# A change to a kernel

A Trainium2 kernel in raw Bass. Each change is traced through the code before it is run; then its result is given, and at the end why.

## The inputs

From the reference program:

~~~python
kernel_name = 'mk_conv_seq_d4_conv_nchw64_578b1a'
~~~

The reference program's inputs, by name, type and shape:

~~~text
x: float32 [4, 64, 64, 64]
L0_conv_dwh_w: float32 [64, 1, 3, 1]
L0_conv_dwh_b: float32 [64]
L0_conv_dww_w: float32 [64, 1, 1, 3]
L0_conv_dww_b: float32 [64]
L0_conv_conv_w: float32 [64, 64, 1, 1]
L0_conv_conv_b: float32 [64]
L0_conv_bn_g: float32 [64]
L0_conv_bn_b: float32 [64]
L0_conv_bn_m: float32 [64]
L0_conv_bn_v: float32 [64]
L0_conv_ln_g: float32 [64]
L0_conv_ln_b: float32 [64]
L0_conv_in_proj_w: float32 [256, 64]
L0_conv_convd_w: float32 [128, 1, 4]
L0_conv_convd_b: float32 [128]
L0_conv_x_proj_w: float32 [36, 128]
L0_conv_dt_proj_w: float32 [128, 4]
L0_conv_dt_proj_b: float32 [128]
L0_conv_A_log: float32 [128, 16]
L0_conv_Dp: float32 [128]
L0_conv_out_proj_w: float32 [64, 128]
L1_conv_hd_w: float32 [96, 64]
L1_conv_hm_in_w: float32 [384, 96]
L1_conv_hm_conv_w: float32 [192, 1, 4]
L1_conv_hm_conv_b: float32 [192]
L1_conv_hm_xproj_w: float32 [198, 192]
L1_conv_hm_dproj_w: float32 [192, 6]
L1_conv_hm_dproj_b: float32 [192]
L1_conv_hm_A_log: float32 [192, 96]
L1_conv_hm_D: float32 [192]
L1_conv_hm_out_w: float32 [96, 192]
L1_conv_hu_w: float32 [64, 96]
L1_conv_hn_gamma: float32 [64]
L1_conv_hn_beta: float32 [64]
L1_conv_hn_mean: float32 [64]
L1_conv_hn_var: float32 [64]
L1_conv_wd_w: float32 [96, 64]
L1_conv_wm_in_w: float32 [384, 96]
L1_conv_wm_conv_w: float32 [192, 1, 4]
L1_conv_wm_conv_b: float32 [192]
L1_conv_wm_xproj_w: float32 [198, 192]
L1_conv_wm_dproj_w: float32 [192, 6]
L1_conv_wm_dproj_b: float32 [192]
L1_conv_wm_A_log: float32 [192, 96]
L1_conv_wm_D: float32 [192]
L1_conv_wm_out_w: float32 [96, 192]
L1_conv_wu_w: float32 [64, 96]
L1_conv_wn_gamma: float32 [64]
L1_conv_wn_beta: float32 [64]
L1_conv_wn_mean: float32 [64]
L1_conv_wn_var: float32 [64]
L2_conv_w1: float32 [32, 64, 3, 3]
L2_conv_b1: float32 [32]
L2_conv_w2: float32 [9, 32, 1, 1]
L2_conv_b2: float32 [9]
L3_conv_in_proj_w: float32 [256, 64]
L3_conv_conv_w: float32 [128, 4]
L3_conv_conv_b: float32 [128]
L3_conv_x_proj_w: float32 [36, 128]
L3_conv_dt_proj_w: float32 [128, 4]
L3_conv_dt_proj_b: float32 [128]
L3_conv_A_log: float32 [128, 16]
L3_conv_D: float32 [128]
L3_conv_out_proj_w: float32 [64, 128]
L3_conv_proj_w: float32 [64, 64]
L3_conv_proj_b: float32 [64]
L3_conv_ln_g: float32 [64]
L3_conv_ln_b: float32 [64]
~~~

## The kernel

This version passes the check below. Parts that the changes do not touch are left out, as marked.

~~~python
from contextlib import ExitStack
import numpy as np
import concourse.bass as bass
from concourse import mybir
F32 = mybir.dt.float32
BF16 = mybir.dt.bfloat16
ALU = mybir.AluOpType
ACT = mybir.ActivationFunctionType
AX_X = mybir.AxisListType.X
B, C, H, W = 4, 64, 64, 64
L = H * W
NT = B * L
TOK = 512
# ... lines 14 to 16 left out
HT = TILES // 2
HIST = 3
# ... lines 19 to 21 left out
D = 128
NS = 16
RANK = 4
DX = 192
NX = 96
RX = 6
EX = 96
JB = DX // 64
SEQ = 64
NSEQ = TOK // SEQ
TB = 2 * SEQ
# ... lines 33 to 38 left out
def phase_conv_norm(nc, sem, ident_in, w, x, seq_s, hn_s):
    with ExitStack() as ctx:
        def sb(name, shape):
            return ctx.enter_context(nc.sbuf_tensor("a_" + name, shape, F32))
# ... lines 43 to 85 left out
        with nc.Block() as block:
# ... lines 87 to 120 left out
            def _(dve):
# ... lines 122 to 145 left out
                for g in range(2):
# ... lines 147 to 149 left out
                    for n in range(5):
                        last = v.tensor_scalar(tapw[q, n, q], convT[q, :], taps[q, n:n + 1], None, ALU.mult)
# ... lines 152 to 228 left out
def phase_mamba(nc, sem, ident_in, tag, w, u_s, res_s, out_s, reset, final):
    with ExitStack() as ctx:
        def sb(name, shape, dtype=F32):
            return ctx.enter_context(nc.sbuf_tensor(tag + name, shape, dtype))
# ... lines 233 to 262 left out
        half = sb("half", [C, 3])
# ... lines 264 to 268 left out
        xc = sb("xc", [D, 2, TOK])
# ... lines 270 to 289 left out
        py = ps("py", [128, 2, TOK])
        BANKS = 3
        AT = dict(conv=4, gates=6, rest=6, low=8, gated=5, out=15, silu_out=3, tanhs=3, high=5,
                  softplus=10, middle=8, log=12, squares=1, rsqrt=4, tanh_out=5, norm=4, steps=10,
                  out_final=10, in_proj0=0, in_proj1=1, gate_proj=2, x_proj=4, dt_proj=8,
                  out_proj=12, variance=12)
# ... lines 296 to 307 left out
        s_ready, s_done, s_out = sem(tag + "ready"), sem(tag + "tile_done"), sem(tag + "stored")
        s_xz, s_tanh, s_v, s_xc, s_gate = (sem(tag + n) for n in ("in_proj", "tanh", "conv", "xc", "gate"))
# ... lines 310 to 325 left out
        with nc.Block() as block:
# ... lines 327 to 368 left out
            def _(dve):
# ... lines 370 to 421 left out
                def gated(T, tp):
                    dve.wait_ge(s_y, (T + 1) * NS + GV)
                    v.tensor_tensor(yz[:], py[:, tp], gate[:, tp], ALU.mult).then_inc(s_yz, 1)
# ... lines 425 to 432 left out
                def product(i, p, r, n):
                    un, bank = i * NS + n, (r + n) % BANKS
                    dve.wait_ge(s_bb, un + 1)
                    v.tensor_tensor(pb[:, bank, :], pb[:, bank, :], dx[:, p], ALU.mult).then_inc(s_b, 1)
# ... lines 437 to 574 left out
            def _(pool):
                tt = nc.gpsimd.tensor_tensor
                pool.wait_ge(s_ready, 1)
                def steps(T, tp):
                    pool.wait_ge(s_sp, T + 1)
                    tt(dt[:, tp], dt[:, tp], sp[:], ALU.add).then_inc(s_dt, 1)
                    pool.wait_ge(s_dt, T + 1)
                    pool.wait_ge(s_xc, T + 1)
                    tt(dx[:, tp], dt[:, tp], xc[:, tp], ALU.mult).then_inc(s_dx, 1)
                def norm(T):
# ... lines 585 to 587 left out
                    tt(n3[:], n1[:], n2[:], ALU.mult).then_inc(s_pn, 1)
                def out_final(T, tp):
# ... lines 590 to 592 left out
                    tt(ot[:], n3[:], res[:, tp], ALU.add).then_inc(s_done, 1)
                steps(0, 0)
                for i, p, r, before, behind in tiles(pool):
                    for n in range(NS):
# ... lines 597 to 600 left out
                        tt(gv[:, n % GV, :], hs[:, n, :], cv[:, n % CV, :], ALU.mult).then_inc(s_g, 1)
# ... lines 602 to 611 left out
            def _(pe):
# ... lines 613 to 622 left out
                def in_proj(T, tp, m, first):
                    if m == 0:
                        pe.wait_ge(s_u[tp], T * 16 + (32 if tp == 0 else 16))
                        if not first:
                            pe.wait_ge(s_rest, T)
                    t.matmul(pf[:], tapw[:, m, :], u[:, tp, 2 * m:2 * m + TOK], start=(m == 0), stop=(m == 1))
                def gate_proj(T, tp, first):
                    if not first:
                        pe.wait_ge(s_act, 2 * T)
                    t.matmul(pg[:], gatew[:], u[0:C, tp, HIST:SLOT], start=True, stop=True).then_inc(s_xz, 1)
                def x_proj(T, tp):
                    pe.wait_ge(s_xc, T + 1)
                    t.matmul(pf[:], wbc[:].rearrange("p a n -> p (a n)"), xc[:, tp], start=True, stop=True).then_inc(s_rows, 1)
                def dt_proj(T, tp):
                    pe.wait_ge(s_gate, T + 1)
                    t.matmul(pg[:], wdt[:], xc[:, tp], start=True, stop=True).then_inc(s_dtp, 1)
                def out_proj(T, tp):
                    pe.wait_ge(s_yz, T + 1)
                    t.matmul(py[0:C, tp], outT[:], yz[:], start=True, stop=True).then_inc(s_o, 1)
# ... lines 642 to 701 left out
def phase_axis(nc, sem, ident_in, tag, w, x_s, pd_s, acc_s, vertical):
    with ExitStack() as ctx:
        def sb(name, shape, dtype=F32):
            return ctx.enter_context(nc.sbuf_tensor(tag + name, shape, dtype))
# ... lines 706 to 708 left out
        tri = sb("tri", [128, TB])
        mask = sb("mask", [128, JB * TB])
        ones = sb("ones", [JB, JB, TB])
# ... lines 712 to 726 left out
        low4 = sb("low4", [128, 16])
        mark = sb("mark", [1, 8])
        xt = sb("xt", [128, 2 * NSEQ * (HIST + SEQ)])
# ... lines 730 to 736 stand in the diff
        dt = rl
        dx = sb("dx", [128, JB, TB])
        dxs = sb("dxs", [128, 2, DX])
        sf = sb("sf", [128, JB * TB])
        sfx = ab
        rest = sf
        pieces = sb("pieces", [128, 3, JB * TB], BF16)
        bct = sb("bct", [128, 2, 2 * 2 * NX])
        lt = sb("lt", [128, 2, 2 * JQ, TB], BF16)
# ... lines 746 to 749 left out
        sm = sb("sm", [128, 2, 4, DX])
        held = sb("held", [128, 2, 8, DX])
        sent = sb("sent", [128, 2, 8, DX])
        tb = sb("tb", [128, 6, 2, TB])
        yb = sb("yb", [128, JB, 2, 64])
        yz = th[:].rearrange("p (j t) -> p j t", j=JB)
        if vertical:
# ... lines 757 to 768 left out
        s_ff, s_fe = sem(tag + "front_full"), sem(tag + "front_free")
        s_th, s_tz, s_act, s_ln, s_dt, s_sf, s_sfx = (sem(tag + n) for n in ("sig_x", "sig_z", "act_step", "log", "dt",
                                                                            "prefix", "suffix"))
        s_p1, s_rest, s_p2, s_pc = (sem(tag + n) for n in ("piece1", "piece_rest", "piece2", "piece3"))
        s_dx, s_dxt, s_e, s_c, s_r = (sem(tag + n) for n in ("dx", "dx_turned", "exponents", "c_made", "ratio_made"))
        s_x, s_z, s_wd, s_add, s_tr = (sem(tag + n) for n in ("products", "sums", "weighted", "added", "tree"))
        s_r0, s_res = sem(tag + "residual_step"), sem(tag + "residual")
# ... lines 776 to 778 left out
        s_da = sem(tag + "block_accumulated")
        s_img, s_st = sem(tag + "image_loaded"), sem(tag + "image_stored")
        PAIRS, GRP, UN = 96, 36, 24
        NT2 = NT // (2 * TB)
        BODY = 6
# ... lines 784 to 814 stand in the diff
        def ahead(what, g, n):
            return max([i + 1 for i, x in enumerate(SUMS[:SUMS.index((what, g, n))]) if x[1] == g] + [0])
        def own(P):
            return sum(1 for k in range(P) if k not in OTHER)
# ... lines 819 to 831 stand in the diff
        inT = raw[0:EX, 128:128 + 2 * DX]
        outw2 = raw[0:EX, 512:512 + 2 * DX].rearrange("e (j g d) -> e j g d", j=JB, g=2)
        upT = raw[0:EX, 1024:1024 + C]
# ... lines 835 to 843 left out
        if vertical:
# ... lines 845 to 847 left out
        with nc.Block() as block:
            @block.sync
            def _(sp):
                def ld(dst, src):
                    sp.dma_start(dst, src).then_inc(s_w, 16)
# ... lines 853 to 865 left out
                def load_x(at, half):
                    b2, row = at
                    for g in range(2):
                        q = slice(64 * g, 64 * g + 64)
                        src = x_s[:, g * HT * TOK:(g + 1) * HT * TOK].rearrange("c (b h w) -> c b h w", b=2, w=W)
                        if vertical:
                            src = src[:, bass.ds(b2, 1), :, bass.ds(row, NSEQ)].squeeze(1)
                            dst = xt3[q, HIST:HIST + SEQ, half * NSEQ:(half + 1) * NSEQ]
                        else:
                            src = src[:, bass.ds(b2, 1), bass.ds(row, NSEQ), :].squeeze(1)
                            dst = xt3[q, half * NSEQ:(half + 1) * NSEQ, HIST:HIST + SEQ]
                        sp.dma_start(dst, src).then_inc(s_xt, 16)
# ... lines 878 to 880 left out
                def val(x):
                    return x if isinstance(x, int) else sp.snap(x)
                def store_columns(G, made):
                    sp.wait_ge(s_fe, made)
                    ring = G % 2 * 8 if isinstance(G, int) else sp.snap((G & 1) * 8)
                    cols4 = acc_s.rearrange("p (b h w) -> p b h w", b=2, w=W)
                    sp.dma_start(cols4[:, bass.ds(val(upper(G, 3)), 1), :, bass.ds(val((G & 7) * 8), 8)].squeeze(1),
                                 stage[:, :, bass.ds(ring, 8)]).then_inc(s_st, 16)
                def load_image(T, p):
                    if not (isinstance(T, int) and T < 2):
                        sp.wait_ge(s_st, val(T * 16 - 16))
                    sp.dma_start(image[:, p, :], acc_s[:, bass.ds(val(T * TB), TB)]).then_inc(s_img, 16)
                def store_image(T, p):
                    sp.wait_ge(s_res, val(T + 2))
                    sp.dma_start(acc_s[:, bass.ds(val(T * TB), TB)], image[:, p, :]).then_inc(s_st, 16)
                def feed(m, k):
                    F = m * 8 + k
                    made, stored, used = val(F + 1), val(F * 96 + 96), val(F * GRP + GRP)
# ... lines 899 to 907 left out
                    sp.wait_ge(s_e, used)
                    for i in range(8):
                        sp.dma_start(lt[16 * i:16 * i + 16, k % 2],
# ... lines 911 to 919 stand in the diff
                        if not (isinstance(F, int) and F < 1):
                            load_image(F - 1, 1 - k % 2)
                for k in range(8):
                    feed(0, k)
                with sp.Fori(0, NT2 // 8 - 1) as m:
# ... lines 925 to 931 stand in the diff
                    load_image(NT2 - 1, 1)
                    store_image(NT2 - 1, 1)
                    sp.wait_ge(s_st, 16 * NT2)
                sp.wait_ge(s_xt, 32 * (NT2 // 4 + 1))
            @block.vector
            def _(dve):
# ... lines 938 to 951 left out
                v.tensor_copy(ones[:], ident[0:JB, 0:JB].unsqueeze(2).broadcast_to([JB, JB, TB]))
                step(v.tensor_tensor_scan(tri[:], mask[:, 0:TB], ident[:], 0.0, ALU.mult, ALU.add))
# ... lines 954 to 964 left out
                for g in range(2):
# ... lines 966 to 969 left out
                    last = v.tensor_copy(inz[q, :, q], pe_e[q, 0, DX:2 * DX].rearrange("p (j d) -> p j d", j=JB))
# ... lines 971 to 1003 left out
                def make_xc(F, q):
                    dve.wait_ge(s_th, F + 1)
                    v.tensor_tensor(xc[:, q].rearrange("p j t -> p (j t)"), pf[:, 0:JB * TB], th[:],
                                    ALU.mult).then_inc(s_fe, 1)
# ... lines 1008 to 1010 left out
                def make_gate(F, q):
                    dve.wait_ge(s_tz, F + 1)
                    v.tensor_tensor(gate[:, q], pf[:, 0:JB * TB], th[:], ALU.mult).then_inc(s_fe, 1)
                def gated(f, q):
                    dve.wait_ge(s_ff, f + 1)
                    v.tensor_tensor(th[:], pf[:, 0:JB * TB], gate[:, q],
                                    ALU.mult).then_inc(s_fe, 1)
                def product(T, par, P, bc_done):
# ... lines 1019 to 1033 left out
                    for m in range(2):
                        ins = v.scalar_tensor_tensor(
                            xr[:, P % 3, m * DX:(m + 1) * DX], cbuf[:, ch % 2, (n + m) % 16, :],
                            bct[:, par, g * 2 * NX + n + m:g * 2 * NX + n + m + 1], pdx[:, g * DX:(g + 1) * DX],
                            ALU.mult, ALU.mult)
                    ins.then_inc(s_x, 1)
                def dx_copy(F):
                    if not (isinstance(F, int) and F == 0):
                        dve.wait_ge(s_xo, F * len(OTHER))
                    v.tensor_copy(dxs[:].rearrange("p g d -> p (g d)"), pdx[:, 0:2 * DX]).then_inc(s_dxs, 1)
                def place(g, u, at):
# ... lines 1045 to 1051 stand in the diff
                        n = RINGED.index((g, u)) if u != KEPT[g][0] else None
                        if n is not None and n >= 3:
                            dve.wait_ge(s_add, T * NA + NA + summed("add", *RINGED[n - 3]))
                        elif not first and n is not None:
                            before = max(m for m in range(len(RINGED)) if m % 3 == n % 3)
                            dve.wait_ge(s_add, T * NA + summed("add", *RINGED[before]))
                        elif not first:
# ... lines 1059 to 1072 stand in the diff
                    if P % 8 == 0:
                        dve.wait_ge(s_r, T * GRP + 3 * ch + 5)
                    if P % 2 == 0:
                        room(T, g, u)
                    dve.wait_ge(s_z, T * PAIRS + P + 1)
                    for m in range(2):
                        ins = v.scalar_tensor_tensor(
                            place(g, u, (P % 2) * 2 + m), pz[:, P % 2, m * DX:(m + 1) * DX],
                            bct[:, par, g * 2 * NX + NX + n + m:g * 2 * NX + NX + n + m + 1],
# ... lines 1082 to 1084 left out
                make_xc(0, 0)
# ... lines 1086 to 1091 left out
                for d in range(9, 11):
                    last = make_decay(d)
                last.then_inc(s_dec, 1)
# ... lines 1095 to 1121 stand in the diff
                def ld(dst, src):
                    act.dma_start(dst, src).then_inc(s_w, 16)
                ld(inT, w["inT"])
# ... lines 1125 to 1141 left out
                def columns(F, gates):
                    act.wait_ge(s_xt, (F >> 2) * 32 + 32)
                    if gates is not None:
                        act.wait_ge(s_ff, gates)
                    a.activation(xs[:], xt3[:, :, bass.ds((F & 7) * 2, 2)].rearrange("p h s -> p s h"),
                                 ACT.Copy).then_inc(s_xs, 1)
                def sig_x(f):
                    act.wait_ge(s_ff, f + 1)
                    a.activation(th[:], pf[:, 0:JB * TB], ACT.Sigmoid).then_inc(s_th, 1)
                def sig_z(f):
                    act.wait_ge(s_ff, f + 1)
                    a.activation(th[:], pf[:, 0:JB * TB], ACT.Sigmoid).then_inc(s_tz, 1)
                def parts(f):
                    act.wait_ge(s_ff, f + 1)
                    a.activation(ab[:], pf[:, 0:JB * TB], ACT.Abs).then_inc(s_act, 1)
                    a.activation(rl[:], pf[:, 0:JB * TB], ACT.Relu).then_inc(s_fe, 1)
# ... lines 1158 to 1162 left out
                def bc_copy(f, q):
                    act.wait_ge(s_ff, f + 1)
                    a.activation(bct[:, q], pf[:, 0:4 * NX], ACT.Copy).then_inc(s_fe, 1)
                def piece1(F):
                    act.wait_ge(s_sfx, F + 1)
                    if not (isinstance(F, int) and F == 0):
                        act.wait_ge(s_pd, F * 96)
                    a.activation(pieces[:, 0], sfx[:], ACT.Copy).then_inc(s_p1, 1)
# ... lines 1171 to 1173 left out
                def out(T, f):
                    act.wait_ge(s_ff, f + 1)
                    if vertical:
                        act.wait_ge(s_st, (T >> 2) * 16 + 16)
                        a.activation(stage[:, :, bass.ds((T & 7) * 2, 2)].rearrange("p h w -> p w h"),
                                     pf[:, 0:TB].rearrange("p (w h) -> p w h", h=H),
                                     ACT.Identity, bias=bsc[:, 1:2], scale=bsc[:, 0:1]).then_inc(s_fe, 1)
                    else:
                        act.wait_ge(s_res, T + 1)
                        a.activation(to[:], pf[:, 0:TB], ACT.Identity, bias=bsc[:, 1:2],
                                     scale=bsc[:, 0:1]).then_inc(s_fe, 1)
                def c_group(T, ch, j, free):
                    G = 3 * ch + j
                    if free:
                        act.wait_ge(s_z, T * PAIRS + 8 * ch - 8)
# ... lines 1189 to 1192 left out
                def triangles(T, q, ch, part, bc_done, start=False):
# ... lines 1194 to 1196 left out
                    for P in mine[part:] if part == len(CUTS) - 1 else mine[part:part + 1]:
                        g, n, i = P // 48, (P % 48) * 2, SCALED.index(P)
                        if not start or i >= RING:
                            act.wait_ge(s_z, T * PAIRS + (SCALED[i - RING] + 1 if i >= RING else
# ... lines 1201 to 1205 left out
                def r_group(T, ch, j, free):
                    G = 3 * ch + j
                    if free:
                        act.wait_ge(s_wd, T * PAIRS + 8 * ch - 6)
# ... lines 1210 to 1212 left out
                if vertical:
                    columns(0, None)
                sig_x(0)
                parts(1)
                log(0)
                bc_copy(2, 0)
                act.wait_ge(s_asel, 1)
                piece1(0)
                piece2(0)
                sig_z(3)
                for d in range(13, 16):
                    last = a.activation(decay[:, :, :, d], asel.rearrange("p (m n) -> p m n", n=NX), ACT.Identity,
                                        scale=low4[:, d:d + 1])
                last.then_inc(s_dec, 1)
                for j in range(2):
# ... lines 1228 to 1279 stand in the diff
                pool.wait_ge(s_go, 1)
                def steps(F):
                    pool.wait_ge(s_ln, F + 1)
                    tt(dt[:], rl[:], ab[:], ALU.subtract).then_inc(s_dt, 1)
                def make_dx(F, q):
                    pool.wait_ge(s_dt, F + 1)
                    if not (isinstance(F, int) and F == 0):
                        pool.wait_ge(s_dxt, F)
                    tt(dx[:].rearrange("p j t -> p (j t)"), dt[:], xc[:, q].rearrange("p j t -> p (j t)"),
                       ALU.mult).then_inc(s_dx, 1)
                def suffix(F):
                    pool.wait_ge(s_sf, F + 1)
                    s3 = sf[:].rearrange("p (s l) -> p s l", l=SEQ)
                    tt(sfx[:].rearrange("p (s l) -> p s l", l=SEQ), s3,
                       s3[:, :, SEQ - 1:SEQ].broadcast_to([128, 2 * JB, SEQ]), ALU.subtract).then_inc(s_sfx, 1)
                def remainder(F):
                    pool.wait_ge(s_p1, F + 1)
                    tt(rest[:], sfx[:], pieces[:, 0], ALU.subtract).then_inc(s_rest, 1)
                def piece3(F):
                    pool.wait_ge(s_p2, F + 1)
                    tt(pieces[:, 2], rest[:], pieces[:, 1], ALU.subtract).then_inc(s_pc, 1)
                def residual(T, p, f):
                    slot = (T & 7) * 2
                    pool.wait_ge(s_fe, f + 1)
                    to3 = to[:].rearrange("p (s l) -> p s l", l=SEQ)
                    tt(to3, to3, xt3[:, bass.ds(slot, 2), HIST:HIST + SEQ], ALU.add).then_inc(s_r0, 1)
                    pool.wait_ge(s_r0, T + 1)
                    pool.wait_ge(s_img, T * 16 + 16)
                    tt(image[:, p, :], image[:, p, :], to[:], ALU.add).then_inc(s_res, 1)
                def add(T, g, u):
                    if (g, u) in CARRIER:
                        n = SENDS.index(CARRIER[g, u])
                        if not (isinstance(T, int) and T == 0 and n == 0):
                            pool.wait_ge(s_da, T * 16 * ND + n * 16)
                    pool.wait_ge(s_wd, T * PAIRS + g * 48 + 2 * u + 4)
                    if ahead("add", g, u):
# ... lines 1316 to 1329 stand in the diff
                        pool.wait_ge(s_dxs, T + 1)
                    pool.wait_ge(s_c, T * GRP + 3 * ch + 3)
                    c2 = cbuf[:, ch % 2, n % 16:n % 16 + 2, :]
                    tt(c2, c2, dxs[:, g:g + 1, :].broadcast_to([128, 2, DX]), ALU.mult).then_inc(s_xo, 1)
                def tree(T, g):
                    pool.wait_ge(s_add, T * NA + NA + ahead("tree", g, 0))
# ... lines 1336 to 1342 stand in the diff
                make_dx(0, 0)
                suffix(0)
                remainder(0)
                piece3(0)
                for d in range(11, 13):
# ... lines 1348 to 1382 stand in the diff
                pe.wait_ge(s_w, 16 * NW)
                t.matmul(pe_e[:, 0, 0:2 * DX], down2, inT, start=True, stop=True).then_inc(s_wps, 1)
                for kk in range(JB):
# ... lines 1386 to 1391 left out
                def front_bias(f, row):
                    if not (isinstance(f, int) and f == 0):
                        pe.wait_ge(s_fe, f)
                    t.matmul(pf[:, 0:JB * TB], brow[:, row, :], ones[:].rearrange("r j t -> r (j t)"), start=True,
                             stop=False, skip_group_check=True)
                def in_proj(F, f, k):
                    j, tap = k // 4, k % 4
                    if vertical:
# ... lines 1400 to 1408 left out
                    if k == 4 * JB - 1:
                        mm.then_inc(s_ff, 1)
                def dt_proj(q, k):
                    j, kk = k // JB, k % JB
                    mm = t.matmul(pf[:, j * TB:(j + 1) * TB], wdt[:, kk, j, :], xc[:, q, kk, :], start=False,
                                  stop=(kk == JB - 1), skip_group_check=True)
                    if k == JB * JB - 1:
                        mm.then_inc(s_ff, 1)
                def bc_proj(q, f, k):
                    g, kk = k // JB, k % JB
                    if k == 0:
                        pe.wait_ge(s_fe, f)
                    mm = t.matmul(pf[:, g * 2 * NX:(g + 1) * 2 * NX], xc[:, q, kk, :], wbc[:, kk, g, :],
                                  start=(kk == 0), stop=(kk == JB - 1))
                    if k == 2 * JB - 1:
                        mm.then_inc(s_ff, 1)
                def gate_proj(F, f, j):
                    if j == 0:
                        pe.wait_ge(s_fe, f)
                    if vertical:
                        xin = xs[:, :, HIST:HIST + SEQ]
                    else:
                        xin = xt3[:, bass.ds((F & 7) * 2, 2), HIST:HIST + SEQ]
                    mm = t.matmul(pf[:, j * TB:(j + 1) * TB].rearrange("p (s l) -> p s l", l=SEQ), inz[:, j, :], xin,
                                  start=True, stop=True)
                    if j == JB - 1:
                        mm.then_inc(s_ff, 1)
# ... lines 1436 to 1443 left out
                def turn_y(T, q, f, k):
                    j = k // 2
                    if k == 0:
                        pe.wait_ge(s_fe, f)
                        pe.wait_ge(s_add, T * NA + 2 * NA)
                    dst = pf[:, j * TB:(j + 1) * TB]
                    if k % 2 == 0:
                        t.matmul(dst, diag_d[:, j, :], xc[:, q, j, :], start=True, stop=False)
                    else:
                        mm = t.matmul(dst, yb[:, j].rearrange("p g d -> p (g d)"), ident[:], start=False, stop=True)
                        if k == 2 * JB - 1:
                            mm.then_inc(s_ff, 1)
                def out_proj(f, j):
                    if j == 0:
                        pe.wait_ge(s_fe, f)
                    mm = t.matmul(pf[:, 0:TB], wo[:, j, :], yz[:, j, :], start=(j == 0), stop=(j == JB - 1))
                    if j == JB - 1:
                        mm.then_inc(s_ff, 1)
                def fill(T, par, ch, j, b):
                    G = 3 * ch + j
# ... lines 1464 to 1466 left out
                    for h in range(2):
                        m = j * 4 + 2 * b + h
                        dst = pe_e[:, G % 2 * 2 + b, :].rearrange("p (n d) -> p n d", d=32)[:, :, 16 * h:16 * h + 16]
# ... lines 1470 to 1472 left out
                def sums(T, P):
                    if P in OTHER:
                        pe.wait_ge(s_xo, T * len(OTHER) + OTHER.index(P) + 1)
# ... lines 1476 to 1482 left out
                    pe.wait_ge(s_wd, T * PAIRS + P + 1)
# ... lines 1484 to 1490 left out
                front_bias(0, 0)
                for k in range(4 * JB):
                    in_proj(0, 0, k)
                front_bias(1, 1)
                for k in range(JB * JB):
                    dt_proj(0, k)
                for k in range(2 * JB):
                    bc_proj(0, 2, k)
                for j in range(JB):
                    gate_proj(0, 3, j)
                turn_dx(0, None)
                pe.wait_ge(s_lt[0], 128)
                pe.wait_ge(s_dec, 3)
                for ch, j in ((0, 0), (0, 1), (0, 2), (1, 0), (1, 1)):
                    for b in range(2):
# ... lines 1506 to 1522 stand in the diff
                                fill(T, par, ch + 2, j, b)
                            elif not last:
                                fill(F, q, ch - 10, j, b)
                        if P == 93 and not last:
                            turn_dx(F, T * OWN + OWN)
                        if P + 2 < PAIRS:
# ... lines 1529 to 1556 stand in the diff
            return ctx.enter_context(nc.sbuf_tensor("f_" + name, shape, dtype))
        def ps(name, shape):
            return ctx.enter_context(nc.psum_tensor("f_" + name, shape, F32))
# ... lines 1560 to 1576 left out
        sm = sb("sm", [128, BLK * 2])
# ... lines 1578 to 1610 left out
        with nc.Block() as block:
# ... lines 1612 to 1645 left out
            def _(dve):
# ... lines 1647 to 1666 left out
                for r in range(3):
                    q = slice(r * REP, r * REP + 2 * K9)
                    last = v.tensor_copy(sel[q], ident[q, q].rearrange("p (g n) -> p n g", g=2).unsqueeze(3)
# ... lines 1670 to 1687 left out
                def softmax(T):
                    dve.wait_ge(s_ex, T + 1)
                    v.tensor_reduce(sm[:], ex[:], AX_X, ALU.add).then_inc(s_d, 1)
                    dve.wait_ge(s_d, T * 5 + 3)
                    v.reciprocal(mx[:], sm[:]).then_inc(s_d, 1)
# ... lines 1693 to 1711 left out
                def product(T, n):
                    dve.wait_ge(s_wb, T * K9 + n + 1)
                    dve.wait_ge(s_sum, T * (K9 - 1) + max(n, 1))
                    v.tensor_tensor(pr[:, n, :].rearrange("p (r c) -> p r c", c=W),
                                    pw[:, n % 3, :].rearrange("p (r c) -> p r c", c=W),
                                    acc[:, bass.ds(row(T) + n // 3, ROWS), n % 3:n % 3 + W], ALU.mult).then_inc(s_pr, 1)
# ... lines 1718 to 1775 left out
            def _(pool):
                tt = nc.gpsimd.tensor_tensor
# ... lines 1778 to 1841 left out
def build(nc, ins, out):
# ... lines 1843 to 1850 left out
    def part(prefix):
# ... lines 1852 to 1918 left out
~~~

## The check

Each version is built for the chip and then run in the instruction-level simulator with its race detector on. The run must end, and the outputs must be finite and agree with the reference within bounds. A version can fail by a data race, a semaphore race, a deadlock, NaN or inf, wrong values, a read of memory that it has not written, or a refusal by the build. The simulator fills memory that was never written with NaN and refuses most reads of bytes that still belong to an earlier tile.

## Change 1, to the kernel above

~~~diff
--- before.py
+++ after.py
@@ -730,7 +730,7 @@
         if vertical:
             xs = sb("xs", [128, 2, HIST + SEQ])
         th = sb("th", [128, JB * TB])
-        xc = sb("xc", [128, 2, JB, TB])
+        xc = sb("xc", [128, 3, JB, TB])
         gate = sb("gate", [128, 2, JB * TB])
         ab = sb("ab", [128, JB * TB])
         rl = sb("rl", [128, JB * TB])
@@ -784,31 +784,46 @@
         TURNS = (NT2 - 2) // BODY
         TERM_S = (0, 0, 0, 1, 1, 1, 2, 2)
         TERM_A = (0, 1, 2, 0, 1, 2, 0, 1)
-        Y_AT, O_AT, X_AT, DT_AT, BC_AT, Z_AT = 2, 3, 4, 5, 6, 7
-        Y_SLOTS = {8: (0, 1), 9: (2, 3), 10: (4,), 11: (5,)}
-        X_SLOTS = {20: (0,), 21: (1,), 22: (2,), 23: (3,), 24: (4, 5), 25: (6, 7), 26: (8,), 27: (9,), 28: (10,), 29: (11,)}
-        DT_SLOTS = {33: (0, 1), 34: (2,), 35: (3,), 36: (4,), 37: (5,), 38: (6,), 39: (7,), 40: (8,)}
-        BC_SLOTS = {44: (0,), 45: (1,), 46: (2,), 47: (3,), 48: (4, 5)}
+        def steps_of(first, last):
+            if first:
+                return dict(X=4, DT=5, BC=6, Z=7)
+            return dict(Y=2, O=3) if last else dict(X=2, DT=3, BC=4, Y=5, O=6, Z=7)
+        X_BIAS, DT_BIAS = 2, 19
+        X_SLOTS = {3: (0,), 4: (1,), 5: (2,), 6: (3,), 7: (4,), 8: (5,), 9: (6, 7), 10: (8, 9), 11: (10,), 12: (11,)}
+        DT_SLOTS = {20: (0, 1), 21: (2,), 22: (3,), 23: (4,), 24: (5,), 25: (6,), 26: (7,), 27: (8,)}
+        BC_SLOTS = {36: (0,), 37: (1,), 38: (2,), 39: (3,), 40: (4, 5)}
+        Y_SLOTS = {52: (0, 1), 53: (2, 3), 54: (4,), 55: (5,)}
+        O_SLOTS, Z_SLOTS = (59, 60, 61), (75, 76, 77)
+        XS_CH, SX_CH, DT_CH, BC_CH, P1_CH, P2_CH, O_CH, SZ_CH = 0, 1, 3, 5, 5, 6, 8, 9
+        STEPS_U, SUFFIX_U, REST_U, PIECE_U, RESID_U = 17, 20, 25, 28, 37
+        XC_P, PREFIX_P, GATED_P, GATE_P = 17, 38, 57, 82
         OTHER = [P for P in range(4, PAIRS) if P % 8 in (3, 5, 7)]
         WIDE = [P for P in range(PAIRS) if P % 2 == 1 and P not in OTHER]
         SCALED = [P for P in range(PAIRS) if P % 2 == 1]
         NS2, RING = len(SCALED), 6
+        THIRD, LEAD = (1, 2), 8
         OWN = PAIRS - len(OTHER)
         SENT = ((0, 2, 4, 6, 8, 10), (0, 2, 4, 6, 8))
         KEPT = [[u for u in range(UN) if u // 2 not in SENT[g]] for g in range(2)]
-        TREE_AT = (34, 47)
+        FOLD_AT = ((1, 3), (1, 22))
+        HELD_AT, TREE_AT = (33, 52), (36, 54)
         RINGED = [(g, u) for g in range(2) for u in KEPT[g][1:]]
-        SENDS = [(g, b) for g in range(2) for b in SENT[g][1:]]
         CARRIER = {}
-        for g, b in SENDS:
-            CARRIER[min((h, u) for h, u in RINGED if h * UN + u > g * UN + 2 * b + 1)] = (g, b)
+        for g in range(2):
+            for b in SENT[g][1:]:
+                CARRIER[min((h, u) for h, u in RINGED if h * UN + u > g * UN + 2 * b + 1)] = (g, b)
+            CARRIER[FOLD_AT[g]] = (g, None)
+        SENDS = [CARRIER[at] for at in sorted(CARRIER)]
+        BLOCKS = [x for x in SENDS if x[1] is not None]
         SUMS = []
-        for U in range(2 * UN):
+        for U in range(3 * UN):
             if (U // UN, U % UN) in RINGED:
                 SUMS.append(("add", U // UN, U % UN))
             for g in range(2):
+                if HELD_AT[g] == U:
+                    SUMS.append(("held", g, 0))
                 if TREE_AT[g] == U:
-                    SUMS += [("held", g, 0), ("held", g, 1), ("tree", g, 0)]
+                    SUMS.append(("tree", g, 0))
         NA, ND = len(SUMS), len(SENDS)
         def summed(what, g, n):
             return SUMS.index((what, g, n)) + 1
@@ -819,13 +834,13 @@
         def upper(i, bits):
             return i >> bits if isinstance(i, int) else (i >> bits).with_bounds(min_val=0, max_val=1)
         def bodies(eng):
-            yield 0, 0, 0, True, False
+            yield 0, 0, 0, 0, True, False
             with eng.Fori(0, TURNS) as m:
                 for k in range(1, BODY + 1):
-                    yield m * BODY + k, k % 2, m * (BODY // 2) + (k + 1) // 2, False, False
+                    yield m * BODY + k, k % 2, k % 3, m * (BODY // 2) + (k + 1) // 2, False, False
             for T in range(TURNS * BODY + 1, NT2):
-                yield T, T % 2, (T + 1) // 2, False, T == NT2 - 1
-        CUTS = (0, 1, 2)
+                yield T, T % 2, T % 3, (T + 1) // 2, False, T == NT2 - 1
+        CUTS = (0, 1)
         raw = cbuf[:].rearrange("p a n d -> p (a n d)")
         raw2 = rbuf[:].rearrange("p a n d -> p (a n d)")
         down2 = raw[0:EX, 0:128]
@@ -911,9 +926,9 @@
                                      pd_s[TERM_S[i]].rearrange("(m d) t -> d m t", d=16)).then_inc(s_lt[k % 2], 16)
                     if vertical:
                         if k == 5:
-                            store_columns(m * 2, val(m * 48 + 24 + O_AT + 1))
+                            store_columns(m * 2, val(m * 48 + 24 + 7))
                         if k == 1 and not isinstance(m, int):
-                            store_columns(m * 2 - 1, val(m * 48 + O_AT + 1))
+                            store_columns(m * 2 - 1, val(m * 48 + 7))
                     else:
                         if not (isinstance(F, int) and F < 2):
                             store_image(F - 2, k % 2)
@@ -925,7 +940,7 @@
                     for k in range(8):
                         feed(m + 1, k)
                 if vertical:
-                    store_columns(NT2 // 4 - 1, (NT2 - 1) * 6 + X_AT + 2)
+                    store_columns(NT2 // 4 - 1, (NT2 - 1) * 6 + 6)
                     sp.wait_ge(s_st, 16 * (NT2 // 4 + 2))
                 else:
                     store_image(NT2 - 2, 0)
@@ -1045,7 +1060,7 @@
                     if u in KEPT[g]:
                         return sm[:, g, at, :] if u == KEPT[g][0] else wr[:, RINGED.index((g, u)) % 3, at, :]
                     k, at = SENT[g].index(u // 2), u % 2 * 4 + at
-                    return held[:, g, at, :] if k == 0 else sent[:, SENDS.index((g, u // 2)) % 2, at, :]
+                    return held[:, g, at, :] if k == 0 else sent[:, BLOCKS.index((g, u // 2)) % 2, at, :]
                 def room(T, g, u):
                     first = isinstance(T, int) and T == 0
                     if u in KEPT[g]:
@@ -1059,14 +1074,14 @@
                             dve.wait_ge(s_add, T * NA + summed("tree", g, 0))
                     elif u % 2 == 0 and u // 2 == SENT[g][0]:
                         if not first:
-                            dve.wait_ge(s_add, T * NA + summed("held", g, 1))
+                            dve.wait_ge(s_add, T * NA + summed("held", g, 0))
                     elif u % 2 == 0:
-                        n = SENDS.index((g, u // 2))
+                        n = BLOCKS.index((g, u // 2))
                         if n >= 2:
-                            dve.wait_ge(s_da, T * 16 * ND + (n - 1) * 16)
+                            dve.wait_ge(s_da, T * 16 * ND + (SENDS.index(BLOCKS[n - 2]) + 1) * 16)
                         elif not first:
-                            before = max(m for m in range(ND) if m % 2 == n % 2)
-                            dve.wait_ge(s_da, T * 16 * ND - ND * 16 + (before + 1) * 16)
+                            before = [x for m, x in enumerate(BLOCKS) if m % 2 == n % 2][-1]
+                            dve.wait_ge(s_da, T * 16 * ND - ND * 16 + (SENDS.index(before) + 1) * 16)
                 def weighted(T, par, P):
                     g, n = P // 48, (P % 48) * 2
                     ch, u = P // 8, (P % 48) // 2
@@ -1095,27 +1110,27 @@
                 product(0, 0, 0, 3)
                 product(0, 0, 1, 3)
                 dx_copy(0)
-                for T, par, half, first, last in bodies(dve):
-                    F, q = T + 1, 1 - par
+                for T, par, third, half, first, last in bodies(dve):
+                    F, q, x3, x1, f_at = T + 1, 1 - par, (third + 1) % 3, (third + 2) % 3, steps_of(first, last)
                     base = T * 6
                     for P in range(PAIRS):
                         if P + 2 < PAIRS:
                             product(T, par, P + 2, None)
                         weighted(T, par, P)
                         if P + 2 >= PAIRS and not last:
-                            product(F, q, P + 2 - PAIRS, base + BC_AT + 1)
+                            product(F, q, P + 2 - PAIRS, base + f_at['BC'] + 1)
                         if P == PAIRS - 1 and not last:
                             dx_copy(F)
-                        if P == 12 and not first:
-                            gated(base + Y_AT, q)
+                        if P == GATED_P and not first:
+                            gated(base + f_at['Y'], q)
                         if not last:
-                            if P == 31:
-                                make_xc(F, q)
-                            if P == 54:
+                            if P == XC_P:
+                                make_xc(F, x3)
+                            if P == PREFIX_P:
                                 prefix(F)
-                            if P == 58:
+                            if P == GATE_P:
                                 make_gate(F, q)
-                gated((NT2 - 1) * 6 + X_AT, 1)
+                gated((NT2 - 1) * 6 + 4, 1)
             @block.scalar
             def _(act):
                 a = nc.scalar
@@ -1228,52 +1243,48 @@
                     c_group(0, 0, j, False)
                 for j in range(2):
                     r_group(0, 0, j, False)
-                for part in CUTS[0:2]:
-                    triangles(0, 0, 0, part, 3, True)
+                triangles(0, 0, 0, 0, 3, True)
                 c_group(0, 0, 2, False)
                 r_group(0, 0, 2, False)
-                triangles(0, 0, 0, 2, None, True)
-                for T, par, half, first, last in bodies(act):
-                    F, q = T + 1, 1 - par
+                triangles(0, 0, 0, 1, None, True)
+                for T, par, third, half, first, last in bodies(act):
+                    F, q, x3, x1, f_at = T + 1, 1 - par, (third + 1) % 3, (third + 2) % 3, steps_of(first, last)
                     base = T * 6
                     for ch in range(12):
                         if ch == 11:
                             if last:
                                 break
-                            TT, nx, free, slot, ready = F, 0, True, q, base + BC_AT + 1
+                            TT, nx, free, slot, ready = F, 0, True, q, base + f_at['BC'] + 1
                         else:
                             TT, nx, free, slot, ready = T, ch + 1, not (first and ch == 0), par, None
                         fresh = first and ch == 0
+                        if ch == XS_CH and vertical and not last:
+                            columns(F, 4 if first else base + 2)
                         c_group(TT, nx, 0, free)
                         r_group(TT, nx, 0, free)
-                        triangles(TT, slot, nx, 0, ready, fresh)
                         c_group(TT, nx, 1, False)
                         r_group(TT, nx, 1, False)
-                        triangles(TT, slot, nx, 1, None, fresh)
-                        if ch == 2 and not first:
-                            out(T - 1, base + O_AT)
-                        if not last:
-                            if ch == 5:
-                                parts(base + DT_AT)
-                            if ch == 6:
-                                bc_copy(base + BC_AT, q)
-                            if ch == 7:
-                                piece1(F)
+                        triangles(TT, slot, nx, 0, ready, fresh)
                         c_group(TT, nx, 2, False)
                         r_group(TT, nx, 2, False)
-                        triangles(TT, slot, nx, 2, None, fresh)
+                        triangles(TT, slot, nx, 1, None, fresh)
                         if not last:
-                            if ch == 0 and vertical:
-                                columns(F, 4 if first else base + 2)
-                            if ch == 3:
-                                sig_x(base + X_AT)
-                            if ch == 5:
+                            if ch == SX_CH:
+                                sig_x(base + f_at["X"])
+                            if ch == DT_CH:
+                                parts(base + f_at["DT"])
                                 log(F)
-                            if ch == 6:
-                                sig_z(base + Z_AT)
-                            if ch == 7:
+                            if ch == BC_CH:
+                                bc_copy(base + f_at["BC"], q)
+                            if ch == P1_CH:
+                                piece1(F)
+                            if ch == P2_CH:
                                 piece2(F)
-                out(NT2 - 1, (NT2 - 1) * 6 + X_AT + 1)
+                            if ch == SZ_CH:
+                                sig_z(base + f_at["Z"])
+                        if ch == O_CH and not first:
+                            out(T - 1, base + f_at["O"])
+                out(NT2 - 1, (NT2 - 1) * 6 + 5)
             @block.gpsimd
             def _(pool):
                 tt = nc.gpsimd.tensor_tensor
@@ -1316,14 +1327,14 @@
                         pool.wait_ge(s_add, T * NA + NA + ahead("add", g, u))
                     tt(sm[:, g], sm[:, g], wr[:, RINGED.index((g, u)) % 3], ALU.add).then_inc(s_add, 1)
                 def send(g, b):
-                    nc.gpsimd.dma_start(held[:, g].rearrange("p a d -> p (a d)"),
-                                        sent[:, SENDS.index((g, b)) % 2].rearrange("p a d -> p (a d)"),
+                    src, dst = (held[:, g, 4:8], held[:, g, 0:4]) if b is None else \
+                        (sent[:, BLOCKS.index((g, b)) % 2], held[:, g])
+                    nc.gpsimd.dma_start(dst.rearrange("p a d -> p (a d)"), src.rearrange("p a d -> p (a d)"),
                                         accum_op=ALU.add).then_inc(s_da, 16)
                 def add_held(T, g):
-                    pool.wait_ge(s_da, T * 16 * ND + (1 + max(n for n in range(ND) if SENDS[n][0] == g)) * 16)
-                    for n in range(2):
-                        pool.wait_ge(s_add, T * NA + NA + ahead("held", g, n))
-                        tt(sm[:, g], sm[:, g], held[:, g, 4 * n:4 * n + 4], ALU.add).then_inc(s_add, 1)
+                    pool.wait_ge(s_da, T * 16 * ND + SENDS.index((g, None)) * 16 + 16)
+                    pool.wait_ge(s_add, T * NA + NA + ahead("held", g, 0))
+                    tt(sm[:, g], sm[:, g], held[:, g, 0:4], ALU.add).then_inc(s_add, 1)
                 def product(T, P):
                     g, n, ch = P // 48, (P % 48) * 2, P // 8
                     if P == OTHER[0]:
@@ -1336,7 +1347,7 @@
                     tt(sm[:, g, 0:2], sm[:, g, 0:2], sm[:, g, 2:4], ALU.add).then_inc(s_tr, 1)
                     pool.wait_ge(s_tr, T * 2 + g + 1)
                     if not (isinstance(T, int) and T == 0):
-                        pool.wait_ge(s_ff, T * 6 + Y_AT + 1)
+                        pool.wait_ge(s_ff, T * 6 + (3 if isinstance(T, int) and T == NT2 - 1 else 6))
                     tt(yb[:, :, g, :], sm[:, g, 0].rearrange("p (j d) -> p j d", j=JB),
                        sm[:, g, 1].rearrange("p (j d) -> p j d", j=JB), ALU.add).then_inc(s_add, 1)
                 steps(0)
@@ -1348,35 +1359,41 @@
                     last = nc.gpsimd.tensor_scalar(decay[:, :, :, d], asel.rearrange("p (m n) -> p m n", n=NX),
                                                    low4[:, d:d + 1], None, ALU.mult)
                 last.then_inc(s_dec, 1)
-                for T, par, half, first, last in bodies(pool):
-                    F, q = T + 1, 1 - par
+                for T, par, third, half, first, last in bodies(pool):
+                    F, q, x3, x1, f_at = T + 1, 1 - par, (third + 1) % 3, (third + 2) % 3, steps_of(first, last)
                     for U in range(48):
                         g, u = U // UN, U % UN
                         if not last:
-                            if U == 24:
+                            if U == STEPS_U:
                                 steps(F)
-                                make_dx(F, q)
-                            if U == 27:
+                                make_dx(F, x3)
+                            if U == SUFFIX_U:
                                 suffix(F)
-                            if U == 30:
+                            if U == REST_U:
                                 remainder(F)
-                            if U == 32:
+                            if U == PIECE_U:
                                 piece3(F)
                         for P in OTHER:
-                            if max((P - 7) // 2, 0) == U:
+                            if max((P - LEAD) // 2, 0) == U:
                                 product(T, P)
                         if (g, u) in RINGED:
                             add(T, g, u)
                         if (g, u) in CARRIER:
                             send(*CARRIER[g, u])
-                        for h in range(2):
-                            if TREE_AT[h] == U:
-                                add_held(T, h)
-                                tree(T, h)
-                        if U == 10 and not first and not vertical:
-                            residual(T - 1, 1 - par, T * 6 + O_AT)
+                        if U == HELD_AT[0]:
+                            add_held(T, 0)
+                        if U == TREE_AT[0]:
+                            tree(T, 0)
+                        if U + 2 * UN == HELD_AT[1] and not first:
+                            add_held(T - 1, 1)
+                        if U + 2 * UN == TREE_AT[1] and not first:
+                            tree(T - 1, 1)
+                        if U == RESID_U and not first and not vertical:
+                            residual(T - 1, 1 - par, T * 6 + f_at['O'])
+                add_held(NT2 - 1, 1)
+                tree(NT2 - 1, 1)
                 if not vertical:
-                    residual(NT2 - 1, 1, (NT2 - 1) * 6 + X_AT + 1)
+                    residual(NT2 - 1, 1, (NT2 - 1) * 6 + 5)
             @block.tensor
             def _(pe):
                 t = nc.tensor
@@ -1506,17 +1523,17 @@
                         fill(0, 0, ch, j, b)
                 sums(0, 0)
                 sums(0, 1)
-                for T, par, half, first, last in bodies(pe):
-                    F, q = T + 1, 1 - par
+                for T, par, third, half, first, last in bodies(pe):
+                    F, q, x3, x1, f_at = T + 1, 1 - par, (third + 1) % 3, (third + 2) % 3, steps_of(first, last)
                     base = T * 6
                     for P in range(PAIRS):
                         ch, at = P // 8, P % 8
                         if P == 84 and not last:
                             pe.wait_ge(s_lt[q], half * 128 + 128)
-                        if at in (2, 3) and ch + 1 < 12:
-                            fill(T, par, ch + 1, 2, at - 2)
-                        elif at in (2, 3) and not last:
-                            fill(F, q, 0, 2, at - 2)
+                        if at in THIRD and ch + 1 < 12:
+                            fill(T, par, ch + 1, 2, THIRD.index(at))
+                        elif at in THIRD and not last:
+                            fill(F, q, 0, 2, THIRD.index(at))
                         if at >= 4:
                             j, b = (at - 4) // 2, at % 2
                             if ch + 2 < 12:
@@ -1529,28 +1546,28 @@
                             sums(T, P + 2)
                         elif not last:
                             sums(F, P + 2 - PAIRS)
+                        if not last:
+                            if P == X_BIAS:
+                                front_bias(base + f_at["X"], 0)
+                            for k in X_SLOTS.get(P, ()):
+                                in_proj(F, base + f_at["X"], k)
+                            if P == DT_BIAS:
+                                front_bias(base + f_at["DT"], 1)
+                            for k in DT_SLOTS.get(P, ()):
+                                dt_proj(x3, k)
+                            for k in BC_SLOTS.get(P, ()):
+                                bc_proj(x3, base + f_at["BC"], k)
                         if not first:
                             for k in Y_SLOTS.get(P, ()):
-                                turn_y(T - 1, q, base + Y_AT, k)
-                            if P in (13, 14, 15):
-                                out_proj(base + O_AT, P - 13)
-                        if not last:
-                            if P == 19:
-                                front_bias(base + X_AT, 0)
-                            for k in X_SLOTS.get(P, ()):
-                                in_proj(F, base + X_AT, k)
-                            if P == 32:
-                                front_bias(base + DT_AT, 1)
-                            for k in DT_SLOTS.get(P, ()):
-                                dt_proj(q, k)
-                            for k in BC_SLOTS.get(P, ()):
-                                bc_proj(q, base + BC_AT, k)
-                            if P in (51, 52, 53):
-                                gate_proj(F, base + Z_AT, P - 51)
+                                turn_y(T - 1, x1, base + f_at["Y"], k)
+                            if P in O_SLOTS:
+                                out_proj(base + f_at["O"], O_SLOTS.index(P))
+                        if not last and P in Z_SLOTS:
+                            gate_proj(F, base + f_at["Z"], Z_SLOTS.index(P))
                 for k in range(2 * JB):
-                    turn_y(NT2 - 1, 1, (NT2 - 1) * 6 + X_AT, k)
+                    turn_y(NT2 - 1, (NT2 - 1) % 3, (NT2 - 1) * 6 + 4, k)
                 for j in range(JB):
-                    out_proj((NT2 - 1) * 6 + X_AT + 1, j)
+                    out_proj((NT2 - 1) * 6 + 5, j)
 def phase_filter(nc, sem, ident_in, w, acc_s, x_s, slots_s):
     with ExitStack() as ctx:
         def sb(name, shape, dtype=F32):
~~~

### Trace

1. Hunks in order.
 - `xc` goes from 2 to 3 slots.
 - The constants block adds `steps_of` (numbering of `s_ff`/`s_fe`), slot tables, `FOLD_AT`, `HELD_AT=(33,52)`, `TREE_AT=(36,54)`, new `CARRIER`/`SENDS`/`BLOCKS`, and `SUMS` built over `range(3*UN)` with one "held" per g.
 - `bodies` also yields `third`; `CUTS` has two parts.
 - The `store_columns` thresholds change.
 - `place`/`room` index `sent` by `BLOCKS` and wait on `s_da`/`s_add`.
 - The DVE loop moves `make_xc`, `prefix`, `make_gate` and `gated`.
 - The ACT prologue and loop are reordered.
 - Pool: `send` gains a fold inside `held`, `add_held` becomes one add, and the `tree` wait on `s_ff` changes.
 - Pool loop: held and tree of g=1 move into the next body.
 - The PE loop uses new slots, and `xc` uses `x3`/`x1`.

2. Body numbering. NT2 = 16384/256 = 64 (NT = 4·4096, TB = 128). TURNS = 62//6 = 10, so the loop covers T=1..60 and then 61, 62, 63 follow. T = 6m+k gives T%3 = k%3 and (T+1)//2 = 3m+(k+1)//2. Both match.

3. Front steps. The prologue makes 0..3. T=0 makes X 4, DT 5, BC 6, Z 7. T=1 (base 6) makes X 8, DT 9, BC 10, Y 11, O 12, Z 13. T=2 starts at 14. T=63 makes base+2 and base+3, and the tail makes base+4 and base+5. PE program order is X, DT, BC, Y (P 52-55), O (59-61), Z (75-77), the same order. `store_columns` for m=0, k=5 waits `s_fe` 31: base 24 (T=4) has O at 30, so 31 completed steps include it. This closes.

4. Does a third `xc` slot get overwritten early? In body T, `make_xc(F, x3)` writes slot (T+1)%3, which held T-2. `turn_y(T-2)` ran in body T-1. `make_xc` waits `s_th`, `sig_x` waits `s_ff` for X of F, and that is reached only after all earlier PE fronts. The final `turn_y(63, 63%3=0)` matches the slot written for F=63. Closed by `dve.wait_ge(s_th, F + 1)`.

5. `th` doubles as `yz`. `gated` writes it at P 57 after Y's `s_ff`, `out_proj` reads it, and `sig_z` rewrites it after the `s_ff` of Z, which PE issues after O. `gate[:, q]` is read at P 57 and rewritten at P 82 on the same engine, with `s_tz` between through PE and ACT. No fault.

6. Sends. For T=0, `CARRIER` places (0,2) at (0,6), up to (0,10) at (0,22), fold 0 at (1,3), (1,2) at (1,6), up to (1,8) at (1,18), and fold 1 at (1,22). No keys collide. Each carrier waits `s_da` for all earlier sends, so the fold `held[:, g, 4:8]` into `0:4` follows the accumulates into `held`. `add_held` waits for the fold's own 16. Closed.

7. `yb` write. `tree(T,0)` at U=36 waits `s_ff` T*6+6. In a middle body Y is base+5, so the count 6 covers it. For T=63 it waits base+3 and Y is base+2. `tree(T-1,1)` uses (T-1)*6+6, covering `turn_y(T-2)`. This holds.

8. `s_add` counting. `add` waits `T * NA + NA + ahead("add", g, u)`. `room` waits `T * NA + summed(...)` for the previous body, and `turn_y` waits `T * NA + 2 * NA`. All three assume body T starts at (T+1)*NA, so the counter starts at NA. The initial increment is in lines left out, but these thresholds fix it in the passing code: a smaller start would block body 0, and a larger one would leave the `room` waits too weak.

9. Order in `SUMS`. KEPT[0] = 2,3,6,7,10,11,..., so RINGED starts (0,3), (0,6), (0,7). `SUMS` lists every add of both g, with held 0 at 33 and tree 0 at 36 in between, and ends with ("held",1,0), ("tree",1,0), since 52 and 54 lie past 47. So `ahead("add",0,3)=0` and `ahead("add",0,6)=1`. Is this the order in which Pool issues?

10. Body 0 by hand. `tree`/`add_held` of g=1 are skipped (`not first`). Adds run with thresholds NA+ahead, and the increments issued total NA-2. `s_add` ends at NA + NA - 2 = 2NA-2.

11. Body 1 (m=0, k=1).
 - U=3: `add(1,0,3)` has `ahead` 0, so no `s_add` wait; the count becomes 2NA-1.
 - U=4: U+48=52, so `add_held(0,1)` runs. It waits NA + ahead("held",1,0) = NA+NA-2, which is met; the count becomes 2NA.
 - U=6: U+48=54 calls for `tree(0,1)`, but the statement `if (g, u) in RINGED: add(T, g, u)` stands before it. `add(1,0,6)` waits 1*NA+NA+1 = 2NA+1.
 The count is 2NA. The missing increment is `tree(0,1)`, which is next on the same Pool stream, behind this wait.

12. Can another increment arrive? The printed increments of `s_add` are in `add`, `add_held` and `tree`, all on Pool. Pool executes its stream in order, so the wait cannot be bypassed. The `add` wait line is a context line in the diff: `pool.wait_ge(s_add, T * NA + NA + ahead("add", g, u))`, guarded by `if ahead(...)`, and `ahead` is 1, so it is emitted. Pool stops. DVE then stops on `s_add` in `room`, and PE stops on `s_xo` and on `turn_y`'s wait.

13. Anything earlier? In body 0 the rearranged ACT parts use thresholds from fronts 4..7 in PE order. `parts` at ch 3 needs DT, which PE makes after `make_xc` at P 17. `bc_copy` at ch 5 follows PE P 36-40. `piece1` follows the prefix at P 38. No cycle shows. Space grows by 384·4 = 1536 bytes per partition for `xc`; the total cannot be formed from the printed lines.

14. Forecast: the g=1 held/tree step moved into the next body, while `s_add` thresholds still count it before that body's adds. The add at (0,6) of body 1 waits for an increment queued behind itself. This is certain on every schedule, given the starting value NA from step 8. The run should stop in a deadlock.

Verdict before the run: it deadlocks (chance of passing: 6 in 100).

### Result

The version deadlocked.

~~~text
DeadlockException: Deadlock detected!
simulate(): machine quiescent with 22 timeline(s) still parked — deadlock:
  Core 0: PL waits for an instruction of its own.
  The program has branches, so an instruction said to be still to come may never run.
  Core 0: PL is stuck at I-17061 (TensorTensor, kernel.py:1328): h_added (Sem135) is 56 and must be >= 57. PL I-17028 (TensorTensor, kernel.py:1328) adds 1 on each pass of its loop, and PL is stuck in that loop at I-17061; 253 more instructions would add to it.
  Core 0: ACT is stuck at I-12981 (RegisterAlu, just before kernel.py:1205): h_sums (Sem133) is 118 and must be >= 120. PE I-20447 (Matmult, kernel.py:1507) adds 1 on each pass of its loop, and PE is stuck in that loop at I-20712; 861 more instructions would add to it.
  Core 0: SP is stuck at I-5241 (DMACopy, kernel.py:
~~~

## Trying a fix

Step 11 found this. `h_added` is likely `s_add`. With NA = 28, Pool's 56 is 2NA, and the needed 57 is `add(1, 0, 6)`'s 2NA + 1. `HELD_AT` and `TREE_AT` must place both carried-over sums before U=3, as the `SUMS` thresholds count them.

~~~diff
--- before.py
+++ after.py
@@ -807,5 +807,5 @@
         KEPT = [[u for u in range(UN) if u // 2 not in SENT[g]] for g in range(2)]
         FOLD_AT = ((1, 3), (1, 22))
-        HELD_AT, TREE_AT = (33, 52), (36, 54)
+        HELD_AT, TREE_AT = (33, 49), (36, 50)
         RINGED = [(g, u) for g in range(2) for u in KEPT[g][1:]]
         CARRIER = {}
~~~

Pool now runs `add_held(T - 1, 1)` at U=1 and `tree(T - 1, 1)` at U=2, before `add(T, 0, 3)`, so the issue order equals `SUMS` and NA stays 28. The fold leaves at U=46 of the body before and needs nothing from the next, so its wait closes no cycle. No space is added. Body 1 past U=6, the moved `residual` and waits in left-out lines remain unproved. Chance of passing: 82 in 100.

The patched version passed the check.

The run confirms the forecast: body 1 gets past U=6 and the check passes; the patch was not run on a chip. The "likely" can go: the printed `sem` line gives `s_add` the name `tag + "added"`, so `h_added` is `s_add`. It cures the fault, since Pool's issue order again equals `SUMS`. Both sums still run in the next body, but the fold at U=46 now has three trips before `add_held`, not six. "must place" is too strong: `SUMS` and its thresholds could instead be rewritten for the later places.

## Why change 1 failed

The rule comes from the code: a count threshold assumes an issue order, so Pool has to issue in `SUMS` order. Before the change `TREE_AT = (34, 47)` kept the held and tree sums of g=1 in their own body, behind its last add. The Trainium skill's PSUM page states that Pool's queue is strict FIFO, so a chip would hang too (not run).

The trace in hindsight. The trace's forecast was right. Step 11 decided it, with steps 8 to 10 supplying the counts. Step 8 inferred the starting value NA without seeing the left-out lines; the stalled count bears it out. Step 12's account of PE is false. `turn_y` for tile 0 asks for 2NA = 56, which the stalled count already meets. `h_sums` is `s_z`, and its 118 is 96 + 22, so PE stopped short of finishing `sums(1, 22)`; 22 is not in `OTHER`, so the printed `s_xo` wait does not hold it there. The message does not name the semaphore on which PE waits. Step 12's account of DVE fits the code: `room(1, 0, 10)` asks `s_add` for 57 too. The patched version settles the questions of steps 4 to 7 and 13 for the simulator, as it differs only in the two positions.

To carry over. When work on an in-order engine is moved into the next loop body but its counting table keeps it in the old one, list the engine's real issue order around the boundary. Check that no wait on the shared counter needs an increment queued behind it, and that none can be met before the work it counts is done, as the wait of `turn_y` is here at 56 without `tree(0, 1)`.
